# A change to a kernel

A Trainium2 kernel in raw Bass. Each change is traced through the code before it is run; then its result is given, and at the end why.

## The inputs

The reference program's inputs, by name, type and shape:

~~~text
x: float32 [4, 256, 256]
ctx_1024: float32 [4, 4096, 256]
L0_xattn_Wq: float32 [256, 256]
L0_xattn_bq: float32 [256]
L0_xattn_Wk: float32 [256, 256]
L0_xattn_bk: float32 [256]
L0_xattn_Wv: float32 [256, 256]
L0_xattn_bv: float32 [256]
L0_xattn_Wh: float32 [256, 256]
L0_xattn_bh: float32 [256]
L0_attn_Wqkv: float32 [256, 768]
L0_attn_bqkv: float32 [768]
L0_attn_Wout: float32 [256, 256]
L0_attn_bout: float32 [256]
L0_attn_omega: float32 [2, 16, 16, 32]
L0_attn_quad_nodes: float32 [2]
L0_attn_quad_weights: float32 [2]
L0_ffn_w_gate: int32 [768, 256]
L0_ffn_w_up: int32 [768, 256]
L0_ffn_w_down: int32 [256, 768]
~~~

## The kernel

This version passes the check below. Parts that the changes do not touch are left out, as marked.

~~~python
import concourse.bass as bass
from concourse import mybir
from contextlib import ExitStack
FP32 = mybir.dt.float32
FP32R = mybir.dt.float32r
BF16 = mybir.dt.bfloat16
INT32 = mybir.dt.int32
ALU = mybir.AluOpType
ACT = mybir.ActivationFunctionType
AX = mybir.AxisListType
B, S, D = 4, 256, 256
T = 4096
# ... lines 13 to 18 left out
NCH = T // CH
# ... lines 20 to 22 left out
STEPS = TT * G
PAIRS = TT // 2
QUAD = 2 * 2
M, R = 32, 2
F = R * M
HID = 768
HB = HID // P
EPS = 1e-5
ROOT_SEED, ROOT_STEPS = float(0x5F3759DF), 3
QUANT = 1.0 / 127.0
KEY_PART = (0, 0, 1)
QUERY_PART = (0, 1, 0)
SLOTS = len(KEY_PART)
HALF = H // CI
ROWS = P // 2
SHIFT = 2 * HALF
APART = SLOTS + 1
LAG = 2
NPROB = 4
AHEAD = 5
BANKS_ALONE = 3
BANKS_HEAD = 4
SAMPLE = 64
DEN_LEAST, DEN_MOST = 2.0 ** -40, 2.0 ** 40
VALUE_SLOTS = {3: 0, 5: 1}
KEY_SLOTS = {9: 0, 13: 1}
FIRST_KEYS = {1: 0, 4: 1}
FIRST_VALUES = {5: 0, 8: 1}
SPLIT_SLOT = 15
SETUP_STEP = 5 * STEPS
UNITS = {0: ("k", 0, 0), 1: ("k", 0, 1), 4: ("k", 1, 0), 5: ("k", 1, 1),
         8: ("v", 0, 0), 10: ("v", 1, 0), 12: ("v", 2, 0), 13: ("v", 3, 0)}
VECTOR_ONLY = ("ln0", "ln1", "ln2", "kbd0", "kbd1", "qcopy", "qcopy0", "fullmax", "o", "on", "o2n", "ss0", "ss1", "norm0", "norm1",
               *(f"gate{k}" for k in range(HB)))
HEAD = ["ln0", "ln0T", "q", "kbd0", "max0", "max1", "kbd1", "max2", "max3", "maxT"]
HEAD_FIRST = ["ln0", "ln0T", "q", "kbd0", "kbd1", "max0", "max1", "max2", "max3", "maxT"]
HEAD_GENERAL = ["ln0", "ln0T", "q", "qcopy0", "fullmax", "maxT", "qcopy"]
AT = {"o": 1, "on": 8, "yT": 12, "wh": 13, "ln1": 13, "ln1T": 19, "qk0": 20, "ss0": 20, "qk1": 22, "ss1": 22, "v": 24,
      "norm0": 26, "norm1": 27, "qkT0": 28, "qkT1": 30,
      "feat0": 38, "feat1": 42, "A0": 46, "A1": 48, "pv0": 52, "feat2": 54, "A2": 58, "A3": 62, "feat3": 64, "pv1": 66,
      "A4": 70, "A5": 74, "pv2": 76, "A6": 78, "A7": 80, "pv3": 84, "o2n": 92, "wout": 94, "ln2": 94,
      "ln2T": 99, "gu0": 100, "gate0": 101, "gu1": 102, "gate1": 103, "gu2": 104, "gate2": 105, "gu3": 106, "gate3": 107,
      "gu4": 110, "gate4": 111, "gu5": 120, "gate5": 121, "down": 124}
TAIL = list(AT)
HEAD_AT = {"ln0": 86, "ln0T": 92, "q": 98, "kbd0": 106, "max0": 108, "kbd1": 110, "max1": 112, "max2": 115,
           "max3": 116, "maxT": 118}
LATE = [f"{n}{k}" for k in range(HB) for n in ("gu", "gate")] + ["down"]
LAST_PRODUCTS = [*(f"late{k}" for k in range(HB)), "yT0", "yT1", "wh0", "wh1", "ln1T0", "ln1T1", "qk0", "qk1", "v", "late_down", "qkT0", "qkT1",
# ... lines 71 to 78 stand in the diff
               "pv1", "feat3", "A4", "A5", "pv2", "A6", "A7", "pv3", "y2T1", *(f"gu{k}" for k in range(HB))]
LAST_POOL = ["var1", "late_out", "feat0", "feat1", "feat2", "feat3", "var2"]
LAST_BANKS = [n for g in range(G) for n in (f"A{2 * g}", f"A{2 * g + 1}", f"pv{g}")]
FEATS = [f"feat{f}" for f in range(G)]
WIDE = FEATS + [f"A{p}" for p in range(H // 2)]
GATES = [f"gu{k}" for k in range(HB)]
WIDE_QUADS = {AT[n] // QUAD for n in WIDE}
ACT_BEHIND = {n: 1 - AT[n] % 2 if AT[n] // QUAD in WIDE_QUADS else QUAD - 1 - AT[n] % QUAD for n in FEATS}
ACT_BEHIND.update({n: (QUAD - 2 if AT[n] % QUAD < 2 else QUAD - 1) - AT[n] % QUAD for n in GATES})
NEEDS = {"maxT": "max3", "qk1": "ln1T", "v": "ln1T", "qkT0": "norm0", "qkT1": "norm1",
         **{n: "qkT1" for n in FEATS}, **{f"A{p}": "qkT1" for p in range(H // 2)},
         **{f"pv{g}": f"A{2 * g + 1}" for g in range(G)},
         **{f"gu{k}": f"gate{k - 2}" if k >= 2 else "ln2T" for k in range(HB)},
         **{f"max{n}": f"kbd{n // 2}" for n in range(4)}}
class Signals(dict):
    NAMES = ("ctx_in", "ctx_split",
             "k_proj", "v_proj",
             "k_out", "v_ready",
             "k_written",
             "scores", "exp_done", "pv_done",
             "mscores", "mreduced",
             "h_in", "x_in", "q_written", "q_stacked", "q_shift", "q_ready", "o_written", "o_in", "o2_written", "o2_in", "stored",
             "product", "operand",
             "variance", "powered",
             "acted", "kfeat",
             "landed")
    def __init__(self, sem, prefix, head):
        for name in self.NAMES:
            self[name] = sem(prefix + name)
        self["k_stacked"] = [sem(prefix + "k_stacked0"), sem(prefix + "k_stacked1")]
        self.stages = {
            "product": ([n for n in head if n not in VECTOR_ONLY], [n for n in TAIL if n not in VECTOR_ONLY]),
            "operand": (head, TAIL),
            "powered": (["ln0"], ["ln1", "ln2"]),
            "acted": ([], FEATS + GATES), "kfeat": ([], FEATS),
        }
    def at(self, kind, clock, name):
        heads, tails, is_tail = clock
        per_head, per_tail = self.stages[kind]
        total = (per_tail if is_tail else per_head).index(name) + 1
        if per_head:
            total = heads * len(per_head) + total
        if per_tail:
            total = tails * len(per_tail) + total
        return total
    def bank(self, clock, name):
        return self.stages["product"][clock[2]].index(name)
    def ready(self, clock, name, banks):
        stages, products = self.stages["operand"][clock[2]], self.stages["product"][clock[2]]
# ... lines 128 to 132 left out
        return self.at("operand", clock, stages[i])
class Interleaved(Signals):
    def __init__(self, sem, prefix):
        super().__init__(sem, prefix, HEAD)
        self.order = [(0, n) for n in HEAD_FIRST]
        for b in range(B):
            self.order += [(tail, n) for step in range(BS) for tail, n in stages_of(b, step)]
# ... lines 140 to 143 left out
    def at(self, kind, clock, name):
        return self.rank[kind][(clock[1] if clock[2] else clock[0], name)]
    def ready(self, clock, name, banks):
# ... lines 147 to 149 left out
        least = self.rank["operand"][(batch, need)]
        products = [s for s in self.order if s in self.rank["product"]]
        k = products.index((batch, name))
        if banks == 1 and k:
            least = max(least, self.rank["operand"][products[k - 1]])
        elif self.bank(clock, name) >= banks:
            least = max(least, self.rank["operand"][products[k - banks]])
        return least
BS = NCH * STEPS
# ... lines 159 to 164 left out
def perceiver(nc, x, ctxT, wqT, bq, wkT, bk, wvT, bv, whT, bh, wqkv, bqkv, wout, bout,
              omega, nodes, weights, wgT, wuT, wdT, out):
    ctx = ExitStack()
    with ctx:
        def sb(name, shape, dt=FP32):
            return ctx.enter_context(nc.sbuf_tensor(name, shape, dt))
        def sem(name):
            return ctx.enter_context(nc.semaphore(name))
# ... lines 173 to 182 left out
        wg_r, wu_r, wd_r = sb("wg", [P, CI, HID], FP32R), sb("wu", [P, CI, HID], FP32R), sb("wd", [P, HB, D], FP32R)
# ... lines 184 to 236 left out
        wu_int = [t[:, 0:HID].bitcast(INT32) for t in (feat_flat, kfeat_flat)]
        hid = flat_amat.rearrange("p (k s) -> p k s", s=S)
        wd_int = [qk[:, :, :].rearrange("p t c -> p (t c)").bitcast(INT32).rearrange("p (k n) -> p k n", n=D),
                  y[:, :, :].bitcast(INT32)]
        x_parts = [sb("x_hi", [P, CI, S], FP32R)[:, :, :], sb("x_lo", [P, CI, S], FP32R)[:, :, :]]
        last_parts = qstacks[(B - 1) % 2]
        def last_part(k, part):
            n = 2 * k + part
            return last_parts[:, n, :] if n < HALF else x_parts[(n - HALF) // CI][:, n % CI, :]
        gate_e, up = kfeat[:, 0, :, :], kfeat[:, 1, :, :]
        wstage = feat_flat
        o2_den, o2_rows = feat_flat[:, 0:S], feat_flat[:, S:S + CI * S].rearrange("p (i s) -> p i s", i=CI)
        o_rows = feat_flat[:, 0:ST * (DH + 1) * DH].rearrange("p (t d u) -> p t d u", t=ST, d=DH + 1)
        wq_rows = kfeat_flat[:, 0:CI * D]
        ps_s = [ctx.enter_context(nc.psum_tensor(f"ps_s{i}", [P, 1024], FP32)) for i in range(2)]
        ps_o = ctx.enter_context(nc.psum_tensor("ps_o", [P, 1024], FP32))
        ps_pa = ctx.enter_context(nc.psum_tensor("ps_pa", [P, 1024], FP32))
        ps_p, ps_a = ps_pa[:, 0:512], ps_pa[:, 512:1024]
        wk_in, wq_in, wv_in, b_in, late_in, om_in, i_in, w_ready = (
            sem(n) for n in ("wk_in", "wq_in", "wv_in", "b_in", "late_in", "om_in", "i_in", "w_ready"))
        b_turned, bv_in, wq_turned = sem("b_turned"), sem("bv_in"), sem("wq_turned")
        setup_dve, setup_pool, setup_pow = sem("setup_dve"), sem("setup_pool"), sem("setup_pow")
        hot_made, hot_rows, hot_in = sem("hot_made"), sem("hot_rows"), sem("hot_in")
        judged = sem("judged")
        fast = Interleaved(sem, "f_")
        general = Signals(sem, "g_", HEAD_GENERAL)
        last_product, last_vector, last_scalar, last_pool, o_in_last, x_last = (
            sem(n) for n in ("l_product", "l_vector", "l_scalar", "l_pool", "o_in_last", "x_last"))
        def product_of(name):
            return last_product, LAST_PRODUCTS.index(name) + 1
        def vector_of(name):
            return last_vector, LAST_VECTOR.index(name) + 1
        def scalar_of(name):
            return last_scalar, LAST_SCALAR.index(name) + 1
        def pool_of(name):
            return last_pool, LAST_POOL.index(name) + 1
        halves = [ps[:, k * 512:(k + 1) * 512] for ps in (ps_s[0], ps_s[1], ps_o) for k in range(2)]
        def last_wide(name):
            if name in FEATS:
# ... lines 276 to 282 stand in the diff
        def looped_passes(eng, body, p0=0):
            body(p0, 0, p0 // 2, True, False)
            with eng.Fori(0, NCH // 2 - 1) as c:
                body(c * 2 + (p0 + 1), 1, c + p0 // 2, False, False)
                body(c * 2 + (p0 + 2), 0, c + (p0 // 2 + 1), False, False)
            body(p0 + NCH - 1, 1, p0 // 2 + NCH // 2 - 1, False, True)
        def bank_of(c, name, clock, alone):
            if not alone or name == "down":
                return ps_pa[:, :] if name in WIDE else ps_a
            if alone == "head":
                k = c.bank(clock, name) % BANKS_HEAD
                return ps_s[k // 2][:, k % 2 * 512:(k % 2 + 1) * 512]
            bank = (ps_s[0], ps_s[1], ps_o)[c.bank(clock, name) % BANKS_ALONE]
            return bank[:, :] if name in WIDE else bank[:, 0:512]
        def by_dims(rows):
            return rows.rearrange("p (a h d) -> p a d h", h=HALF, d=DH)
        def by_heads(w):
            return w[:, :, :].rearrange("p i (j d h) -> p (i j) d h", j=CI, d=DH)
        def keys_bank(q, j):
            return ps_a if (q, j) in ((0, 1), (1, 0), (1, 1), (2, 0)) else ps_p
        def head_of(b):
            return (b, b - 1, False)
        def tail_of(b):
            return (b + 2, b, True)
        def stages_at(b, step):
            return [(n, tail_of(of) if n in TAIL else head_of(of)) for of, n in stages_of(b, step)]
        def head_of_step(g, j):
            return j // CI * HALF + CI * g + j % CI
        def head_general(b):
            return (b, b, False)
        def tail_general(b):
            return (b + 1, b, True)
        def wr(a):
            return a.rearrange("(i p) n -> p i n", p=P)
        def write_heads(eng, c, j):
            t, e = j // CI, j % CI
            eng.dma_start(oscr[t].rearrange("d (g e) s -> e d g s", e=CI)[e],
                          o_sb[32 * j:32 * j + 2 * DH, :, :]).then_inc(c["o_written"], 16)
        @block.sync
        def _(sp):
# ... lines 323 to 361 left out
            def write_queries(c, clock):
                wait_all((c["operand"], c.at("operand", clock, "q")))
# ... lines 364 to 372 left out
            def shift_queries(c, clock, into, name="maxT"):
                wait_all((c["operand"], c.at("operand", clock, name)))
# ... lines 375 to 377 left out
            def write_output(c, clock):
                wait_all((c["operand"], c.at("operand", clock, "o")))
# ... lines 380 to 387 left out
            def turn_values(c, clock, tails):
                wait_all((c["operand"], c.at("operand", clock, "pv3")))
# ... lines 390 to 395 left out
            def store(c, clock, b):
                b = address(b)
                wait_all((c["operand"], c.at("operand", clock, "down")))
# ... lines 399 to 424 left out
            for b in range(B):
                for p in range(NCH):
                    q = b * NCH + p
                    if p == 0 and b:
                        load_x(fast, b - 1,
                               *([(fast["operand"], fast.at("operand", tail_of(b - 2), "down"))] if b > 1 else []))
                        write_output(fast, tail_of(b - 1))
# ... lines 432 to 436 left out
                    if p == 1 and b == B - 1:
                        sp.wait_ge(fast["product"], fast.at("product", head_of(b), "ln0T"))
                        sp.dma_start(xh[:, :, :], x[b:b + 1, :, :].rearrange("b (i p) d -> p (b i) d", p=P)
                                     ).then_inc(x_last, 16)
                    if p == 1 and b + 1 < B:
                        load_head(fast, b + 1, (fast["product"], fast.at("product", head_of(b), "ln0T")))
                    if b and p == AT["pv3"] // STEPS:
                        turn_values(fast, tail_of(b - 1), b - 1)
# ... lines 445 to 453 left out
                    if b and b < B - 1 and p == AT["down"] // STEPS:
                        store(fast, tail_of(b - 1), b - 1)
            sp.wait_ge(*vector_of("o0"))
# ... lines 457 to 465 left out
            for t in range(ST):
                sp.wait_ge(*vector_of(f"out{t}"))
# ... lines 468 to 471 left out
            with sp.If(sp.value_load(verdict_int[0:1, 0:1]) < 1):
# ... lines 473 to 478 left out
                with sp.Fori(0, B) as b:
# ... lines 480 to 484 left out
                    def general_pass(attend):
                        def body(p, par, half, first, last):
                            q = b * (2 * NCH) + p
                            if attend and first:
                                used = (c["mscores"], b * BS + BS)
                            elif attend:
                                used = (c["scores"], b * BS + (p - NCH) * STEPS)
                            elif first:
                                used = (c["exp_done"], b * BS + 2)
                            else:
                                used = (c["mscores"], b * BS + p * STEPS)
# ... lines 496 to 511 left out
        def _(pe):
            mm = nc.tensor.matmul
            unit_out, wide_out = [None], [0]
            def project(c, unit, q, par, bank=ps_p):
# ... lines 516 to 524 left out
                else:
                    for k in range(CI):
                        for n, (a, w) in enumerate(((hi, wv[0]), (lo, wv[0]), (hi, wv[1]))):
                            last = mm(ps_p[:, 0:D], a[:, k, j * P:(j + 1) * P], w[:, k, :],
                                      start=(k == 0 and n == 0), stop=(k == CI - 1 and n == 2))
                    last.then_inc(c["v_proj"], 1)
            def project_keys(q, j):
# ... lines 532 to 540 left out
                if wide_out[0]:
                    pe.wait_ge(fast["operand"], wide_out[0])
# ... lines 543 to 545 left out
            def project_values(q, pair):
# ... lines 547 to 552 left out
                if wide_out[0]:
                    pe.wait_ge(fast["operand"], wide_out[0])
                unit_out[0] = (fast["v_ready"], q * PAIRS + pair + 1)
                hi, lo = ctx_hi[q % 2], ctx_lo[q % 2]
                for t in range(2):
                    rows = slice((2 * pair + t) * P, (2 * pair + t + 1) * P)
                    for k in range(CI):
                        for n, (a, w) in enumerate(((hi, wv[0]), (lo, wv[0]), (hi, wv[1]))):
                            last = mm(ps_p[:, t * D:(t + 1) * D], a[:, k, rows], w[:, k, :],
# ... lines 562 to 587 left out
            def stage(c, name, clock, alone):
                pe.wait_ge(c["operand"], c.ready(clock, name, BANKS_HEAD if alone == "head" else BANKS_ALONE if alone else 1))
                if name in WIDE and not alone:
                    pe.wait_ge(*unit_out[0])
                    wide_out[0] = c.at("operand", clock, name)
# ... lines 593 to 595 left out
                if name in ("ln0T", "ln1T", "ln2T"):
# ... lines 597 to 628 left out
                elif kind == "feat":
                    for i in range(2):
                        for e in range(2):
                            at, pair = e * 512 + i * S, 2 * n + e
                            rows32 = slice(pair % 4 * 32, pair % 4 * 32 + 32)
                            last = mm(bank[:, at:at + S], om_sb[rows32, pair // 4, :], qkT[rows32, 2 * i + pair // 4, :],
                                      start=True, stop=True, skip_group_check=True)
                elif kind == "A":
                    f = n // 2
                    pe.wait_ge(c["kfeat"], c.at("kfeat", clock, f"feat{f}"))
                    for first, at in ((0, 0), (P, S)):
                        for e in range(2):
                            rows64 = slice(e * ROWS, (e + 1) * ROWS)
                            last = mm(bank[:, e * 512 + at:e * 512 + at + S - first], kfeat[rows64, f % 2, n % 2, first:first + P],
# ... lines 643 to 655 left out
                elif name == "down":
                    for k in range(HB - 1 if alone else 0, HB):
                        last = down_part(c, k, bank)
                last.then_inc(c["product"], 1)
            def down_part(c, k, bank, clock=None):
                if clock is not None:
                    pe.wait_ge(c["operand"], c.at("operand", clock, f"gate{k}"))
                for t in range(ST):
                    last = mm(bank[:, t * D:(t + 1) * D], hid[:, k, t * P:(t + 1) * P], wd_r[:, k, :].bitcast(FP32),
                              start=k + t == 0, stop=k == HB - 1, skip_group_check=True)
                return last
            def warm(bank, count):
                for _ in range(count):
                    mm(bank[:, 0:P], ident[:, :], ident[:, :], start=True, stop=True)
            def products(c, names, clock, alone=False):
                for name in names:
                    if alone and name[:4] == "gate" and name != "gate0":
                        down_part(c, int(name[4:]) - 1, ps_a, clock)
                    if name not in VECTOR_ONLY:
                        stage(c, name, clock, alone)
            def value_product(c, n, s, par, starts, stops, vtile):
# ... lines 677 to 683 left out
                for j in range(GH):
                    last = mm(ps_o[32 * j:32 * j + DH + 1, g * S:(g + 1) * S],
# ... lines 686 to 719 left out
            def fast_values(n):
                b, q, s = n // BS, n // STEPS, n % STEPS
                if b and n % BS == 0:
                    pe.wait_ge(fast["operand"], fast.at("operand", tail_of(b - 1), "o"))
# ... lines 724 to 743 left out
            warm(ps_s[1], 10)
            pe.wait_ge(b_in, 32)
            pe.wait_ge(setup_dve, 2)
            mm(ps_s[1][:, 512:512 + 2 * CI], ident_heads, b_rows[:, :], start=True, stop=True).then_inc(b_turned, 1)
            warm(ps_s[1], 5)
            for j in range(CI):
                project_keys(0, j)
            products(fast, ["ln0T"], head_of(0), "head")
            pe.wait_ge(wq_turned, 1)
            products(fast, ["q"], head_of(0), "head")
            warm(ps_p, 10)
            products(fast, ["max0", "max1", "max2", "max3", "maxT"], head_of(0), "head")
            pe.wait_ge(setup_dve, 3)
            project_values(0, 0)
            warm(ps_a, 3)
            for b in range(B):
                for p in range(NCH):
                    q = b * NCH + p
                    if p == 0:
                        pe.wait_ge(fast["q_stacked"], (b + 1) * Q_STACKED)
                        pe.wait_ge(fast["q_shift"], (b + 1) * 16)
                    if p == 0 and b == 1:
                        pe.wait_ge(late_in, 16 * 22)
                        pe.wait_ge(w_ready, 1)
                    if q < 2:
                        pe.wait_ge(hot_in, 16 * (q + 1))
                    pe.wait_ge(fast["k_stacked"][p % 2], (q // 2 + 1) * STACKED)
                    for s in range(0, STEPS, QUAD):
                        n = q * STEPS + s
                        if b and (p * STEPS + s) // QUAD in WIDE_QUADS:
                            for half in (0, 2):
                                for t in (0, 1):
                                    fast_scores(b, q, s + half + t)
                                for t in (0, 1):
                                    fast_slot(b, p, s + half + t)
                                values_up_to(n + half)
                        else:
                            for t in (0, 1):
                                fast_scores(b, q, s + t)
                            values_up_to(n)
                            for t in (2, 3):
# ... lines 785 to 790 stand in the diff
                    last = nc.tensor.transpose(bank[:, i * P:(i + 1) * P], rows[:, t, i * P:(i + 1) * P], ident[:, :])
                return last
            def rows_by(bank, t, w, n, col=0):
                for k in range(CI):
                    last = mm(bank[:, 0:n], xT[:, k, t * P:(t + 1) * P], w[:, k, col:col + n], start=k == 0, stop=k == CI - 1)
                return last
            def last_features(f):
                bank = last_wide(f"feat{f}")
                for i in range(2):
                    for e in range(2):
                        at, pair = e * 512 + i * S, 2 * f + e
                        rows32 = slice(pair % 4 * 32, pair % 4 * 32 + 32)
                        last = mm(bank[:, at:at + S], om_sb[rows32, pair // 4, :], qkT[rows32, 2 * i + pair // 4, :],
                                  start=True, stop=True, skip_group_check=True)
                last.then_inc(last_product, 1)
            def last_pairs(n):
                f, bank = n // 2, last_wide(f"A{n}")
                for first, at in ((0, 0), (P, S)):
                    for e in range(2):
                        rows64 = slice(e * ROWS, (e + 1) * ROWS)
                        last = mm(bank[:, e * 512 + at:e * 512 + at + S - first], kfeat[rows64, f % 2, n % 2, first:first + P],
                                  feat[rows64, f % 2, n % 2, 0, first:S], start=True, stop=True, skip_group_check=True)
                last.then_inc(last_product, 1)
            def last_values(g):
                pe.wait_ge(*vector_of(f"A{2 * g + 1}"))
                pe.wait_ge(*scalar_of(f"A{2 * g + 1}"))
                bank = last_wide(f"pv{g}")
                for j in range(GH):
                    mm(bank[32 * j:32 * j + DH + 1, 0:S], v1[:, 0, g * GH + j, :], amat[:, j, 0:S],
                       start=True, stop=False, skip_group_check=True)
                    last = mm(bank[32 * j:32 * j + DH + 1, P:S], v1[:, 1, g * GH + j, :], amat[:, j, S:S + P],
                              start=False, stop=True, skip_group_check=True)
                last.then_inc(last_product, 1)
            def last_gates(k):
                if k >= 4:
                    pe.wait_ge(*vector_of(f"gu{k - 4}"))
                bank = last_gate_bank(k)
                for i, w in enumerate((wg_r, wu_r)):
                    for n in range(CI):
                        for part in range(2):
                            last = mm(bank[:, i * S:(i + 1) * S], w[:, n, k * P:(k + 1) * P],
                                      x_parts[part][:, n, :], start=n + part == 0, stop=n + part == CI)
                last.then_inc(last_product, 1)
            def last_down(k):
                pe.wait_ge(*vector_of(f"gate{k}"))
                for t in range(ST):
                    for part in range(2):
                        last = mm((ps_p, ps_a)[t][:, 0:D], last_part(k, part)[:, t * P:(t + 1) * P], wd_r[:, k, :],
                                  start=k + part == 0, stop=k + part == HB)
                    if k == HB - 1:
                        last.then_inc(last_product, 1)
            def late_gates(k):
                if k >= 3:
                    pe.wait_ge(*vector_of(f"late{k - 3}"))
                bank = late_bank(k)
                for i, w in enumerate((wg_r, wu_r)):
                    for n in range(CI):
                        for part in range(2):
                            last = mm(bank[:, i * S:(i + 1) * S], w[:, n, k * P:(k + 1) * P],
                                      x_parts[part][:, n, :], start=n + part == 0, stop=n + part == CI)
                last.then_inc(last_product, 1)
            def late_down(k):
                for t in range(ST):
                    last = mm(ps_p[:, t * D:(t + 1) * D], hid[:, k, t * P:(t + 1) * P], wd_r[:, k, :].bitcast(FP32),
                              start=k + t == 0, stop=k == HB - 1, skip_group_check=True)
                if k == HB - 1:
                    last.then_inc(last_product, 1)
# ... lines 858 to 874 stand in the diff
            for t in range(ST):
                pe.wait_ge(*(scalar_of("ln1T1") if t else vector_of("ln1T0")))
                rows_by(halves[t], t, wqkv_sb, 2 * D).then_inc(last_product, 1)
            pe.wait_ge(judged, 3)
# ... lines 879 to 887 stand in the diff
                    last = nc.tensor.transpose(halves[2 + t][:, i * P:(i + 1) * P], qk[:, t, i * P:(i + 1) * P], ident[:, :])
                last.then_inc(last_product, 1)
            pe.wait_ge(*vector_of("qkT0"))
            pe.wait_ge(*scalar_of("qkT1"))
            for f in range(2):
                last_features(f)
            warm(ps_o, 10)
            pe.wait_ge(*vector_of("v"))
            for g in range(G):
                pe.wait_ge(*pool_of(f"feat{g}"))
                last_pairs(2 * g)
                if g:
                    pe.wait_ge(*scalar_of(f"pv{g - 1}"))
                if g == 0:
                    pe.wait_ge(*scalar_of("late_down"))
                last_pairs(2 * g + 1)
                if g + 2 < G:
                    pe.wait_ge(*vector_of(f"feat{g}"))
                    last_features(g + 2)
                if g == G - 1:
                    for t in range(ST):
                        for k in range(G - 1):
                            nc.tensor.transpose(halves[t][:, k * P:(k + 1) * P], o_sb[:, k, t * P:(t + 1) * P], ident[:, :])
                last_values(g)
            pe.wait_ge(*scalar_of(f"pv{G - 1}"))
            for t in range(ST):
                k = G - 1
                nc.tensor.transpose(halves[t][:, k * P:(k + 1) * P], o_sb[:, k, t * P:(t + 1) * P], ident[:, :]
                                    ).then_inc(last_product, 1)
            warm(ps_p, 3)
            for t in range(ST):
                pe.wait_ge(*vector_of(f"o2T{t}"))
                turn_rows(halves[2 + t], t, y).then_inc(last_product, 1)
            for t in range(ST):
                pe.wait_ge(*(scalar_of("y2T1") if t else vector_of("y2T0")))
                rows_by(halves[4 + t], t, wout_sb, D).then_inc(last_product, 1)
            warm(ps_p, 7)
            for t in range(ST):
                pe.wait_ge(*vector_of(f"xn2_{t}"))
                for i in range(CI):
                    last = nc.tensor.transpose(halves[2][:, i * S + t * P:i * S + (t + 1) * P], xn[:, t, i * P:(i + 1) * P],
                                               ident[:, :])
            last.then_inc(last_product, 1)
            warm(ps_p, 4)
            pe.wait_ge(*vector_of("ln2T"))
            for k in range(HB):
# ... lines 934 to 936 left out
            for k in (HB - 2, HB - 1):
                last_down(k)
            pe.wait_ge(judged, 3)
            with pe.If(pe.value_load(verdict_int[0:1, 0:1]) < 1):
# ... lines 941 to 947 left out
                with pe.Fori(0, B) as b:
                    products(c, ["ln0T", "q"], head_general(b))
                    def maximum_pass(p, par, half, first, last_chunk):
# ... lines 951 to 953 left out
                        q, n0 = b * (2 * NCH) + p, b * BS + p * STEPS
# ... lines 955 to 970 left out
                    def general_attend(p, par, half, first, last_chunk):
                        attend_pass(c, b, b * (2 * NCH) + p, b * BS + (p - NCH) * STEPS,
# ... lines 973 to 977 left out
        def _(pool):
# ... lines 979 to 991 left out
            def power(c, name, clock):
                pool.wait_ge(c["variance"], c.at("powered", clock, name))
# ... lines 994 to 1020 left out
            for k, part in zip((0, HB - CI), wd_int):
                n = part.shape[1]
                pool.dma_start(part, wr(wdT)[:, k:k + n, :]).then_inc(i_in, 16)
            def weighted(c, f, clock):
                pool.wait_ge(c["acted"], c.at("acted", clock, f"feat{f}"))
# ... lines 1026 to 1035 left out
            for b in range(B):
                for step in range(BS):
                    for name, clock in stages_at(b, step):
                        stage(fast, name, clock)
            def last_power(name):
                pool.wait_ge(*vector_of(name))
                pool.tensor_tensor(rstd[:, :], veps[:, :], half_power[:, :], ALU.pow).then_inc(last_pool, 1)
            last_power("var1")
            pool.wait_ge(*scalar_of("late_down"))
# ... lines 1045 to 1059 left out
        def _(act):
# ... lines 1061 to 1065 left out
            def stage(c, name, clock, alone=False):
                if name in FEATS:
                    every = feat[:, FEATS.index(name) % 2, :, :, :].rearrange("p b c s -> p (b c s)")
                    act.wait_ge(c["operand"], c.at("operand", clock, name))
                    nc.scalar.activation(every, every, ACT.Exp, bias=node_neg[:, :]).then_inc(c["acted"], 1)
                else:
                    k = GATES.index(name)
                    act.wait_ge(c["product"], c.at("product", clock, name))
# ... lines 1074 to 1076 left out
            def loop_of_steps(c, b):
                with act.Fori(0, 2) as half:
                    for s in range(BS // 2):
                        probabilities(c, b * BS + half * (BS // 2) + s, s % STEPS)
# ... lines 1081 to 1085 left out
            for n in range(B * BS):
# ... lines 1087 to 1091 left out
                for name in FEATS + GATES:
                    if n >= BS and AT[name] + ACT_BEHIND[name] == n % BS and not (n >= (B - 1) * BS and name in LATE):
                        stage(fast, name, tail_of(n // BS - 1))
# ... lines 1095 to 1098 left out
            def last_corner(n):
                act.wait_ge(*vector_of(f"A{n}"))
# ... lines 1101 to 1104 left out
            def last_exponential(f):
                every = feat[:, f % 2, :, :, :].rearrange("p b c s -> p (b c s)")
                act.wait_ge(*vector_of(f"feat{f}"))
                nc.scalar.activation(every, every, ACT.Exp, bias=node_neg[:, :]).then_inc(last_scalar, 1)
            act.wait_ge(fast["pv_done"], B * BS)
            nc.scalar.activation(o_sb[:, G // 2:G, :], ps_o[:, 512:1024].rearrange("p (g s) -> p g s", s=S), ACT.Copy
                                 ).then_inc(last_scalar, 1)
            act.wait_ge(*vector_of("o0"))
# ... lines 1113 to 1115 left out
            for k in range(HB):
                act.wait_ge(*product_of(f"late{k}"))
                if k >= 2:
                    act.wait_ge(*vector_of(f"late_gate{k - 2}"))
# ... lines 1120 to 1122 left out
            last_columns("yT1", "yT1", halves[3])
            last_columns("ln1T1", "ln1T1", halves[3])
            for t in range(ST):
                act.wait_ge(*vector_of(f"qk{t}"))
                nc.scalar.activation(feat[:, 0, t, :, :].rearrange("p c s -> p (c s)"), qk[:, t, :], ACT.Square
                                     ).then_inc(last_scalar, 1)
            act.wait_ge(*product_of("late_down"))
            nc.scalar.activation(y[:, :, :], ps_p.rearrange("p (t d) -> p t d", t=ST), ACT.Copy, scale=QUANT ** 3 / 2
                                 ).then_inc(last_scalar, 1)
            act.wait_ge(*product_of("qkT1"))
            nc.scalar.activation(qkT[:, :, P:S], halves[3].rearrange("p (i s) -> p i s", i=4), ACT.Copy
# ... lines 1134 to 1143 left out
            last_columns("y2T1", "y2T1", halves[3])
            for k in range(HB):
                act.wait_ge(*product_of(f"gu{k}"))
                if k >= 2:
                    act.wait_ge(*vector_of(f"gate{k - 2}"))
# ... lines 1149 to 1160 left out
        def _(dve):
# ... lines 1162 to 1169 left out
            def keys_out(c, q, j, bank=ps_p):
# ... lines 1171 to 1178 left out
            def values_out(c, vt, tile, par, steps_before):
# ... lines 1180 to 1182 left out
                v.tensor_tensor(values[par][:, tile, :, 0:DH],
                                ps_p[:, 0:D].rearrange("p (h d) -> p h d", h=H),
                                bv_sb[:, :].rearrange("p (h d) -> p h d", h=H), ALU.add).then_inc(c["v_ready"], 1)
            def fast_values_out(q, pair):
# ... lines 1187 to 1189 left out
                v.tensor_tensor(values[q % 2][:, 2 * pair:2 * pair + 2, :, 0:DH].rearrange("p t h d -> p (t h) d"),
                                ps_p[:, :].rearrange("p (n d) -> p n d", d=DH), bv_pair[:, :, :],
                                ALU.add).then_inc(fast["v_ready"], 1)
            def layernorm(c, name, clock):
# ... lines 1194 to 1201 left out
                dve.wait_ge(c["powered"], c.at("powered", clock, name))
# ... lines 1203 to 1241 left out
            def stage(c, name, clock, alone=False):
# ... lines 1243 to 1253 left out
                if name not in VECTOR_ONLY:
                    bank = bank_of(c, name, clock, alone)
                    dve.wait_ge(c["product"], c.at("product", clock, name))
# ... lines 1257 to 1259 left out
                elif name == "ln2T":
# ... lines 1261 to 1299 left out
                elif name in ("qcopy", "qcopy0"):
# ... lines 1301 to 1312 left out
                    if name == "qcopy":
                        dve.sem_inc(c["operand"], 1)
                        return
                elif name == "o":
                    dve.wait_ge(c["pv_done"], tails * BS + (BS + (NPROB if c is general else 0)))
                    last = v.tensor_copy(o_sb[:, :, :], ps_o[:, :].rearrange("p (g s) -> p g s", g=G))
                elif name == "on":
# ... lines 1320 to 1326 left out
                    last.then_inc(c["operand"], 1)
# ... lines 1328 to 1362 left out
                elif kind == "feat":
                    v.tensor_scalar(feat[:, n % 2, :, :, :].rearrange("p b c s -> p (b c s)"), bank[:, :],
                                    clip_most[:, :], clip_least[:, :], ALU.min, ALU.max).then_inc(c["operand"], 1)
# ... lines 1366 to 1372 left out
                elif kind == "gu":
                    dve.wait_ge(c["acted"], c.at("acted", clock, name))
# ... lines 1375 to 1381 left out
                last.then_inc(c["operand"], 1)
            for i in range(2):
                v.memset(values[i][:, :, :, DH:DH + 1], 1.0)
            v.memset(ps_o[:, :], 0.0)
# ... lines 1386 to 1415 left out
            def setup_tail():
# ... lines 1417 to 1431 left out
                for k, part in zip((0, HB - CI), wd_int):
# ... lines 1433 to 1464 left out
            def last_norm(product, var):
                for t in range(ST):
                    dve.wait_ge(*product_of(f"{product}{t}"))
                    v.tensor_tensor(xh[:, t, :], xh[:, t, :], halves[4 + t][:, 0:D], ALU.add)
                    dve.drain()
                    v.bn_stats(stats[:, t, :], xh[:, t, :])
                dve.drain()
                for t in range(ST):
                    v.bn_aggr(mv[:, t, :], stats[:, t, :])
                dve.drain()
                v.tensor_scalar(veps[:, :], mv[:, :, 1], EPS, None, ALU.add).then_inc(last_vector, 1)
                dve.wait_ge(*pool_of(var))
                for t in range(ST):
                    v.tensor_scalar(xn[:, t, :], xh[:, t, :], mv[:, t, 0:1], rstd[:, t:t + 1], ALU.subtract, ALU.mult
                                    ).then_inc(last_vector, 1)
            def last_clip(f):
                dve.wait_ge(*product_of(f"feat{f}"))
                v.tensor_scalar(feat[:, f % 2, :, :, :].rearrange("p b c s -> p (b c s)"), last_wide(f"feat{f}")[:, :],
                                clip_most[:, :], clip_least[:, :], ALU.min, ALU.max).then_inc(last_vector, 1)
            def last_masks(n):
                dve.wait_ge(*product_of(f"A{n}"))
                blocks = last_wide(f"A{n}")[:, :].rearrange("p (e b k) -> p e b k", e=2, k=P)
                into = amat[:, n % 2 * 2:n % 2 * 2 + 2, :].rearrange("p e (b k) -> p e b k", k=P)
                v.tensor_tensor(into[:, :, 0:3:2, :], blocks[:, :, 0:3:2, :],
                                causal[:, 0:P].unsqueeze(1).unsqueeze(1).to_broadcast([P, 2, 2, P]), ALU.mult
                                ).then_inc(last_vector, 1)
            dve.wait_ge(fast["pv_done"], B * BS)
            v.tensor_copy(o_sb[:, 0:G // 2, :], ps_o[:, 0:512].rearrange("p (g s) -> p g s", s=S)).then_inc(last_vector, 1)
            dve.wait_ge(x_last, 16)
            add_bias(bh_sb)
            def late_gate(k):
                dve.wait_ge(*scalar_of(f"late{k}"))
                v.tensor_tensor(hid[:, k, :], up[:, k % 2, :], late_bank(k)[:, 0:S], ALU.mult).then_inc(last_vector, 1)
                dve.drain()
                v.scalar_tensor_tensor(hid[:, k, :], gate_e[:, k % 2, :], 1.0, hid[:, k, :], ALU.add, ALU.mult
                                       ).then_inc(last_vector, 1)
            for k in range(4):
                late_gate(k)
            dve.wait_ge(fast["stored"], (B - 2) * 16)
            for t, landed in enumerate(((fast["o_in"], (B - 1) * (16 * ST) + 16), (o_in_last, 16))):
                dve.wait_ge(*landed)
# ... lines 1506 to 1513 stand in the diff
            dve.wait_ge(judged, 2)
            v.tensor_reduce(verdict[:, :], ps_a[0:1, 0:P], AX.X, ALU.min)
            dve.drain()
            v.tensor_copy(verdict_int[:, :], verdict[:, :]).then_inc(judged, 1)
            last_columns("ln1T0", halves[2])
            for t in range(ST):
                dve.wait_ge(*product_of(f"qk{t}"))
                v.tensor_tensor(qk[:, t, :], halves[t], bqkv_sb[:, 0:2 * D], ALU.add).then_inc(last_vector, 1)
                if t == 0:
                    add_bias(bout_sb)
            for t in range(ST):
                dve.wait_ge(*scalar_of(f"square{t}"))
                v.tensor_reduce(ss[:, t, :], feat[:, 0, t, :, :].rearrange("p c s -> p (c s)").rearrange("p (h d) -> p h d", d=DH),
                                AX.X, ALU.add)
            every, roots = (a[:, :, :].rearrange("p t h -> p (t h)") for a in (ss, rnorm))
            dve.drain()
            v.tensor_scalar(every, every, 1e-24, None, ALU.max)
            dve.drain()
            inverse_root(roots, every, feat[:, 1, 0, 0, 0:ST * 2 * H])
            dve.drain()
            for t in range(ST):
                qk3 = qk[:, t, :].rearrange("p (h d) -> p h d", d=DH)
                v.tensor_tensor(qk3, qk3, rnorm[:, t, :].unsqueeze(2).to_broadcast([P, 2 * H, DH]), ALU.mult
                                ).then_inc(last_vector, 1)
            dve.wait_ge(*product_of("qkT0"))
            v.tensor_copy(qkT[:, :, 0:P], halves[2].rearrange("p (i s) -> p i s", i=4)).then_inc(last_vector, 1)
            for f in range(2):
                last_clip(f)
            dve.wait_ge(*product_of("v"))
            v.tensor_tensor(v1[:, :, :, 0:DH], ps_a.rearrange("p (t h d) -> p t h d", t=ST, d=DH),
                            bqkv_sb[:, 2 * D:3 * D].rearrange("p (h d) -> p h d", h=H).unsqueeze(1).to_broadcast([P, ST, H, DH]),
                            ALU.add).then_inc(last_vector, 1)
            for g in range(G):
                for n in (2 * g, 2 * g + 1):
                    last_masks(n)
                if g + 2 < G:
                    dve.wait_ge(*product_of(f"A{2 * g + 1}"))
                    last_clip(g + 2)
            dve.wait_ge(*pool_of("late_out"))
            for t in range(ST):
                dve.wait_ge(*product_of(f"o2T{t}"))
                normalise(halves[t], t, 1e-6).then_inc(last_vector, 1)
                dve.drain()
            last_columns("y2T0", halves[2])
            last_norm("wout", "var2")
            dve.wait_ge(*product_of("ln2T"))
            cut(x_parts[0], x_parts[1], halves[2].rearrange("p (i s) -> p i s", i=CI)).then_inc(last_vector, 1)
            for k in range(HB):
# ... lines 1562 to 1566 left out
                if k >= HALF // 2:
                    dve.wait_ge(*product_of(f"gu{HB - 1}"))
                cut(last_part(k, 0), last_part(k, 1), hid[:, k, :]).then_inc(last_vector, 1)
            for t in range(ST):
                dve.wait_ge(*product_of(f"down{t}"))
                v.scalar_tensor_tensor(y[:, t, :], (ps_p, ps_a)[t][:, 0:D], QUANT ** 3 / 2, xh[:, t, :], ALU.mult, ALU.add
                                       ).then_inc(last_vector, 1)
            dve.wait_ge(judged, 3)
            with dve.If(dve.value_load(verdict_int[0:1, 0:1]) < 1):
                dve.wait_ge(fast["landed"], 1)
                c = general
                v.memset(ps_o[:, :], 0.0)
# ... lines 1579 to 1586 left out
                with dve.Fori(0, B) as b:
                    for name in ("ln0", "ln0T", "q", "qcopy0"):
                        stage(c, name, head_general(b))
                    def maximum_pass(p, par, half, first, last_chunk):
                        q, n0 = b * (2 * NCH) + p, b * BS + p * STEPS
                        for s in range(STEPS):
# ... lines 1593 to 1597 left out
                            if s in UNITS:
# ... lines 1599 to 1601 left out
                                if kind == "v" and last_chunk:
                                    values_out(c, b * (NCH * TT), j, 1 - par, b * BS)
# ... lines 1604 to 1608 left out
                    def general_attend(p, par, half, first, last_chunk):
# ... lines 1610 to 1612 left out
                        if not last_chunk:
                            for tile in range(TT):
                                values_out(c, b * (NCH * TT) + (p - NCH + 1) * TT, tile, 1 - par,
                                           b * BS + (p - NCH) * STEPS)
# ... lines 1617 to 1643 left out
~~~

## The check

Each version is built for the chip and then run in the instruction-level simulator with its race detector on. The run must end, and the outputs must be finite and agree with the reference within bounds. A version can fail by a data race, a semaphore race, a deadlock, NaN or inf, wrong values, a read of memory that it has not written, or a refusal by the build. The simulator fills memory that was never written with NaN and refuses most reads of bytes that still belong to an earlier tile.

## Change 1, to the kernel above

~~~diff
--- before.py
+++ after.py
@@ -71,8 +71,8 @@
                  "feat0", "feat1", "A0", "A1", "feat2", "pv0", "A2", "A3", "feat3", "pv1", "A4", "A5", "pv2", "A6", "A7", "pv3",
                  "o2T0", "o2T1", "y2T0", "y2T1", "wout0", "wout1", "ln2T", "gu0", "gu1", "gu2", "gu3", "gu4", "gu5",
                  "down0", "down1"]
-LAST_VECTOR = ["o0", *(f"{n}{k}" for k in range(4) for n in ("late", "late_gate")), "y0", "late4", "late_gate4", "y1",
-               "late5", "late_gate5", "yT0", "var1", "xn1_0", "xn1_1", "ln1T0", "qk0", "qk1", "norm0", "norm1", "qkT0",
+LAST_VECTOR = ["o0", *(f"{n}{k}" for k in range(4) for n in ("late", "late_gate")), "y0", "y1", "yT0",
+               "late4", "late_gate4", "late5", "late_gate5", "var1", "xn1_0", "xn1_1", "ln1T0", "qk0", "qk1", "norm0", "norm1", "qkT0",
                "feat0", "feat1", "v", "A0", "A1", "feat2", "A2", "A3", "feat3", "A4", "A5", "A6", "A7", "o2T0", "o2T1", "y2T0",
                "var2", "xn2_0", "xn2_1", "ln2T", *(f"{n}{k}" for k in range(HB) for n in ("gu", "gate")), "out0", "out1"]
 LAST_SCALAR = ["o1", *(f"late{k}" for k in range(HB)), "yT1", "ln1T1", "square0", "square1", "late_down", "qkT1", "feat0", "feat1", "A0", "A1", "pv0", "feat2", "A2", "A3",
@@ -276,7 +276,7 @@
                 return ps_s[FEATS.index(name) % 2]
             return (ps_o, ps_pa)[LAST_BANKS.index(name) % 2]
         def late_bank(k):
-            return (halves[0], halves[1], ps_p)[k % 3]
+            return (halves[0], halves[1], ps_a)[k % 3]
         def last_gate_bank(k):
             return halves[(0, 1, 4, 5)[k % 4]]
         block = ctx.enter_context(nc.Block())
@@ -785,6 +785,9 @@
                                 fast_scores(b, q, s + t)
                             for t in range(QUAD):
                                 fast_slot(b, p, s + t)
+                            if n + QUAD > B * BS - 6 * QUAD:
+                                pe.wait_ge(fast["operand"], fast.at("operand", tail_of(B - 2), "ln2T"))
+                                warm(ps_a, 5)
             values_up_to(B * BS)
             def turn_rows(bank, t, rows):
                 for i in range(CI):
@@ -858,17 +861,23 @@
             pe.wait_ge(fast["operand"], fast.at("operand", tail_of(B - 2), "ln2T"))
             for k in range(HB):
                 late_gates(k)
+            pe.wait_ge(*vector_of("late3"))
+            for k in range(3):
+                pe.wait_ge(*vector_of(f"late_gate{k}"))
+                late_down(k)
             for t in range(ST):
                 pe.wait_ge(*vector_of(f"y{t}"))
                 turn_rows(halves[2 + t], t, y).then_inc(last_product, 1)
             for t in range(ST):
                 pe.wait_ge(*(scalar_of("yT1") if t else vector_of("yT0")))
                 rows_by(halves[4 + t], t, wh_sb, D).then_inc(last_product, 1)
+            pe.wait_ge(*vector_of(f"late{HB - 1}"))
             pe.wait_ge(judged, 1)
             nc.tensor.transpose(ps_a[0:1, 0:P], den_ok[:, 0:1], ident[:, :]).then_inc(judged, 1)
-            pe.wait_ge(*vector_of(f"late_gate{HB - 1}"))
-            for k in range(HB // 2):
+            for k in (3, 4):
+                pe.wait_ge(*vector_of(f"late_gate{k}"))
                 late_down(k)
+            warm(ps_o[:, 512:1024], 2)
             for t in range(ST):
                 pe.wait_ge(*vector_of(f"xn1_{t}"))
                 turn_rows(halves[2 + t], t, xn).then_inc(last_product, 1)
@@ -879,9 +888,9 @@
             for t in range(ST):
                 last = rows_by(ps_a[:, t * D:(t + 1) * D], t, wqkv_sb, D, 2 * D)
             last.then_inc(last_product, 1)
-            for k in range(HB // 2, HB):
-                late_down(k)
-            warm(ps_o, 4)
+            pe.wait_ge(*vector_of(f"late_gate{HB - 1}"))
+            late_down(HB - 1)
+            warm(ps_o, 18)
             for t in range(ST):
                 pe.wait_ge(*vector_of(f"norm{t}"))
                 for i in range(4):
@@ -1506,8 +1515,9 @@
                 v.reciprocal(rden[:, t, :], o_rows[:, t, DH, :])
                 dve.drain()
                 scaled_rows(t).then_inc(last_vector, 1)
-                late_gate(4 + t)
             last_columns("yT0", halves[2])
+            for k in range(4, HB):
+                late_gate(k)
             check_rows()
             dve.sem_inc(judged, 1)
             last_norm("wh", "var1")
~~~

### Trace

1. The diff, hunk by hunk.
   - `LAST_VECTOR` now runs o0, late0, late_gate0 … late3, late_gate3, y0, y1, yT0, late4, late_gate4, late5, late_gate5, var1. It fixes the counts on `last_vector`.
   - `late_bank(k)`: k = 2 and 5 move from `ps_p` to `ps_a`.
   - The fast loop on PE gains, in the `else` branch, a wait on `fast["operand"]` for ln2T and `warm(ps_a, 5)`.
   - The PE tail runs `late_down(0..2)` early into `ps_p`, then late5 and judged waits, `late_down(3)` and `(4)`, and `warm(ps_o[:, 512:1024], 2)`.
   - After v, `late_down(5)` follows a `late_gate5` wait, and `warm(ps_o, 18)` replaces 4 warms.
   - On DVE, `late_gate(4)` and `(5)` move behind `last_columns("yT0", ...)`.

2. Does the DVE issue order match the new list? DVE runs o0, then `for k in range(4): late_gate(k)`, each giving late and late_gate. The t loop then gives y0 and y1, `last_columns("yT0", halves[2])` gives yT0, `late_gate(4)` and `(5)` give four more, and `last_norm` gives var1. With o0 = 1: late3 = 8, late_gate3 = 9, y0 = 10, y1 = 11, yT0 = 12, late4 = 13, late_gate4 = 14, late5 = 15, late_gate5 = 16, var1 = 17. The list and the code agree.

3. Does PE still match `LAST_PRODUCTS`? Its order is late0..5, yT0, yT1, wh0, wh1, ln1T0, ln1T1, qk0, qk1, v, late_down. `late_down(k)` increments only under `if k == HB - 1`, so the early calls add nothing and the k = 5 call comes after v. The counts hold.

4. Can the new order close a cycle of waits? PE issues late0..5 first; `late_gates(5)` needs vector late2 (6). PE then wants late3 (8) and late_gate0..2, which DVE reaches once ACT has signalled late0..3. ACT's late5 needs late_gate3 (9), before y0. DVE waits for yT0, which PE issues after y0, and PE has nothing pending on late4 by then. PE's late5 wait comes after wh1, while DVE's late4 needs only ACT's late4 and products already issued. `judged` reaches 1 after `check_rows()`, ahead of `last_norm`. No cycle appears in the printed lines.

5. The wait and warm in the fast loop. n steps by 4; the test passes for n ≥ B·BS − 24. `AT["down"]` = 124 suggests BS is 128, though its constants are left out; then the first hit is step 104 of the last batch, after ln2T's slot 99 has been issued. The same ln2T wait already stood just after the loop. DVE's ln2T operand increment comes after its reads of `ps_a`, and the late products of that batch are excluded (`name in LATE`). Later `ps_a` use is `late_gates(2)`, on PE itself. What DVE waits for before ln2T is partly left out, but nothing printed depends on a PE instruction past step 107.

6. `late_bank` in `ps_a`. k = 2 writes it, ACT reads it, DVE reads its first 256 columns and signals late2. k = 5 waits for vector late2. DVE's late follows `scalar_of("late2")`, so both readers are finished. The judged transpose into `ps_a[0:1, 0:P]` comes after `pe.wait_ge(*vector_of(f"late{HB - 1}"))`, which covers the k = 5 readers. Closed.

7. Does the `ps_p` accumulation survive being split? `late_down(0)` opens with `start` at k + t = 0, which by the Trainium skill's PSUM page clears the written bits over the whole bank. Until `late_down(5)`, PE writes halves[2..5] (in `ps_s[1]` and `ps_o`), `ps_a` for the judged row and v, and halves[0..1] for qk. None is `ps_p`. `hid[:, k, :]` is read after the matching late_gate wait at k = 0..5. The sum stands.

8. The new `warm(ps_o[:, 512:1024], 2)`. `halves` lists `(ps_s[0], ps_s[1], ps_o)` by k, so halves[4] = `ps_o[:, 0:512]` and halves[5] = `ps_o[:, 512:1024]`. The `warm` matmul writes `bank[:, 0:P]`, so columns 512..639 of `ps_o`, with `start=True`. What lives there? `rows_by(halves[4 + t], t, wh_sb, D)` at t = 1 put wh1 in `ps_o[:, 512:768]`. Its reader is DVE's `last_norm("wh", "var1")`: `dve.wait_ge(*product_of("wh1"))`, then `v.tensor_tensor(xh[:, t, :], xh[:, t, :], halves[4 + t][:, 0:D], ALU.add)`, which covers columns 512..767.

9. Is that read ordered before the warm? PE's last waits before it are vector late5 (15), `judged` ≥ 1, and late_gate3 and late_gate4 (9 and 14, already met). DVE does `dve.sem_inc(judged, 1)` immediately before `last_norm`, so none of these lies behind the halves[5] read. The first increment from inside that `last_norm` is var1 (17), and PE waits for `xn1_0` only after the warm. PE needs only one transpose and four small matmuls after judged, while DVE first does the t = 0 add, a drain and `bn_stats`. So the warm both overwrites half of wh1 and shares a bank with DVE unsynchronised. The skill's PSUM page calls a TensorE write against a VectorE read in one bank and quadrant a collision. The fault stands.

10. The remaining warm, `warm(ps_o, 18)`, writes `ps_o[:, 0:128]`, halves[4]. PE waited for `xn1_0` and `xn1_1` long before, and those follow both adds in `last_norm`. Safe, and it shows by contrast what the other lacks. Its next ps_o users, the A pairs, are later PE writes.

11. Forecast. Steps 2 to 7 and 10 turn up no earlier stop: counts, waits and the split sum hold. The two-matmul warm in `ps_o[:, 512:1024]` has no wait separating it from DVE's read of wh1, on any schedule. Wrong numbers in xh would follow from the overwrite, but the unordered PSUM write and read are what the race detector should meet first.

Verdict before the run: it fails with a data race (chance of passing: 3 in 100).

### Result

The version failed with a data race.

~~~text
PsumBankConflict: PSUM bank conflict (core 0): DVE READ(ps_o) and the earlier PE WRITE(ps_o) both use PSUM bank 5, partitions 0-31, and nothing orders them: the earlier instruction is PE instruction #5900 and engine DVE is only synchronized with PE instructions through #5893.
Prior Instruction I-8482 :  PE Matmult out=[dt.float32@ps_o_set+512:[[1024, 128], [1, 128]]] in=[dt.float32@ident_set:[[128, 128], [1, 128]], dt.float32@ident_set:[[128, 128], [1, 128]]] start_tensor_calc=True stop_tensor_calc=True tile_size=(128, 128) tile_position=(0, 0) 
Current Instruction I-14337 : DVE TensorTensor wait:S[l_product]>=10 out=[dt.float32@xh_set+256:[[512, 128], [1, 256]]] in=[dt.float32@xh_set+256:[[512, 128], [1, 256]], dt.float32@ps_o_set+512:[[1024, 128], [1, 256]]] op=AluOpType.add 
~~~

## Trying a fix

Steps 8 and 9 found this fault: PE #5900 is `warm(ps_o[:, 512:1024], 2)`; DVE I-14337 reads wh1 there, bank 5, synchronised only through #5893. The warm needs a bank whose readers PE has awaited; `halves[0]` qualifies through vector late3.

~~~diff
--- before.py
+++ after.py
@@ -878,5 +878,5 @@
                 pe.wait_ge(*vector_of(f"late_gate{k}"))
                 late_down(k)
-            warm(ps_o[:, 512:1024], 2)
+            warm(halves[0], 2)
             for t in range(ST):
                 pe.wait_ge(*vector_of(f"xn1_{t}"))
~~~

`halves[0]` last held late3, whose ACT and DVE readers finish before vector late3; PE has already waited for it. The next printed write there is PE's own qk0, which starts afresh, and the open `ps_p` sum and the judged row in `ps_a` stay untouched. No count or wait changes. The remaining risk is a reader in left-out lines, or a later fault of the split sum that the first stop hid. Chance of passing: 88 in 100.

The patched version passed the check.

The run confirms that the message is gone and that nothing behind it fails the check; it does not show a chip's behaviour, since the patched version was not run on one. The patch cures the fault by using a bank whose readers PE has already awaited. It adds no wait and keeps both filler matmuls, so no overlap and no part of the change is given up. That no left-out line reads `halves[0]` there remained likely only.

## Why change 1 failed

The rule is in the message and in the Trainium skill's PSUM page: two engines must not use one bank and quadrant unordered. A DVE wait for wh1 orders the read after the product, but does not hold back later PE writes. Before the change, PE's next printed write to `halves[5]` was the A0 product, behind the waits for `xn1_0` and `xn1_1`, which follow both adds.

A chip could give wrong numbers: the page reports collisions with wrong reads, and an early warm replaces half of wh1 with identity products (not run).

The trace in hindsight. Steps 8 and 9 decided it: they named the bank, the columns, the DVE reader and the missing wait. One detail is false. Step 10 says "Its next ps_o users, the A pairs"; the next is `warm(ps_o, 10)`, issued before `last_pairs(0)`. It is also a PE write, so the closing holds. The counts 6, 8, 9 and 12 to 17, and the four `late_down` matmuls, recount correctly. Step 5 rested on left-out lines for BS = 128 and for DVE's waits before ln2T. The patched version keeps that loop wait and the moved `late_gate` calls, and its pass in the simulator supports steps 4 to 7 there.

To carry over. When a filler matmul is added to a PSUM bank, list the last read or write of that bank by each other engine and check that a PE wait ahead of the filler is signalled after each of them, since a wait on an earlier step of the reading engine does not cover it.
